# A change to a kernel

A Trainium2 kernel in raw Bass. Each change is traced through the code before it is run; then its result is given, and at the end why.

## The inputs

From the reference program:

~~~python
kernel_name = 'mk_gnn_ffn_d1_gnn_r8_933d51'
~~~

The reference program's inputs, by name, type and shape:

~~~text
x: float32 [1250, 512]
src: int32 [20000]
dst: int32 [20000]
L0_gnn_W_self: float32 [512, 512]
L0_gnn_W_neigh: float32 [512, 512]
L0_gnn_b: float32 [512]
L0_ffn_w_gate: float32 [1408, 512]
L0_ffn_w_up: float32 [1408, 512]
L0_ffn_w_down: float32 [512, 1408]
~~~

## The kernel

This version passes the check below. Parts that the changes do not touch are left out, as marked.

~~~python
from contextlib import ExitStack
import concourse.bass as bass
from concourse import mybir
F32 = mybir.dt.float32
F32R = mybir.dt.float32r
BF16 = mybir.dt.bfloat16
U16 = mybir.dt.uint16
I32 = mybir.dt.int32
# ... lines 9 to 15 stand in the diff
Q_EPS = 1e-5
SLOPE = 0.01
def gnn_ffn(nc, x, src, dst, w_self, w_neigh, bias, w_gate, w_up, w_down, out):
    N, D = x.shape
    E = src.shape[0]
    F = w_gate.shape[0]
    TP = 125
    NT = N // TP
    KD = D // P
    NF = F // P
# ... lines 26 to 40 stand in the diff
    CW = 512
    base = 17408
# ... lines 43 to 49 stand in the diff
        base += -(-size // 32) * 32
    assert base <= 229368, base
    used = {"small": 0}
    def place(name, shape, dt, region, offset=0):
        return nc.alloc_sbuf_tensor_at(name, shape, dt, offset=at[region] + offset)
    def small(name, shape, dt):
        width = {F32: 4, F32R: 4, I32: 4, BF16: 2, U16: 2}[dt]
        for n in shape[1:]:
            width *= n
        o = used["small"]
        used["small"] = o + -(-width // 32) * 32
        assert used["small"] <= 13184, 0
        return place(name, shape, dt, "small", o)
    x_sb = place("x_sb", [TP, NT, D], F32, "x")
    tq_gu = place("tq_gu", [P, 2 * NF, D], BF16, "tq_gu")
    tq_d = place("tq_d", [P, KD, F], BF16, "tq_d")
    xnT = place("xnT", [P, NT, D], F32, "xz")
# ... lines 67 to 79 stand in the diff
    e_i = place("e_i", [P, 4, P], I32, "a")
    e_f = place("e_f", [P, 4, P], F32, "a", 4 * P * 4)
    x1_hi = place("x1_hi", [P, NT, KD, TQ], F32R, "w")
    x1_lo = place("x1_lo", [P, NT, KD * P], F32R, "xz")
    h_slots = 4
    h_hi = place("h_hi", [P, h_slots, CW], F32R, "y")
    h_lo = place("h_lo", [P, h_slots, CW], F32R, "y", h_slots * CW * 4)
    g_acc = place("g_acc", [P, 2, CW], F32, "y", 8 * CW * 4)
    u_acc = place("u_acc", [P, 2, CW], F32, "y", 10 * CW * 4)
    sg = place("sg", [P, 2, CW], F32, "y", 12 * CW * 4)
    hh = place("hh", [P, 2, CW], F32, "y", 14 * CW * 4)
# ... lines 91 to 95 left out
    assert 16 * CW * 4 <= at["a"] - at["y"] and NT * KD * TQ * 4 <= at["y"] - at["w"]
    ident = small("ident", [P, P], F32)
    ident_b = small("ident_b", [P, P], BF16)
    ones = small("ones", [P, P], F32)
    ones_r = small("ones_r", [P, 2], F32R)
    eps = small("eps", [P, 1], F32)
    iota = small("iota", [P, 512], U16)
    win0 = small("win0", [P, NCP], F32)
    dst_f = small("dst_f", [P, NCP], F32)
    src_hi = small("src_hi", [P, NCP], F32)
# ... lines 106 to 112 stand in the diff
    nscale = small("nscale", [P, 132], F32)
    thr = small("thr", [P, 132], F32)
    bn = small("bn", [P, NT, 6], F32)
    mv = small("mv", [P, NT, 2], F32)
    sd = small("sd", [P, NT], F32)
    rs = small("rs", [P, NT], F32)
    rdeg = small("rdeg", [P, NT], F32)
    ss = small("ss", [P, NT], F32)
    nrm = small("nrm", [P, NT], F32)
    inv = small("inv", [P, NT], F32)
# ... lines 123 to 131 left out
    with ExitStack() as ctx:
        bank = [ctx.enter_context(nc.psum_tensor(f"bank{i}", [P, 512], F32)) for i in range(8)]
        def bf(i):
            return bank[i][:, :].bitcast(BF16)
        def sem(name):
            return ctx.enter_context(nc.semaphore(name))
        const_done = sem("const_done")
        edges_in = sem("edges_in")
        LN_GROUPS = [(0, 1), (1, 2), (2, 4), (4, NT)]
        x_in = [sem(f"x_in{a}") for a, _ in LN_GROUPS]
        w_neigh_in = sem("w_neigh_in")
        w_self_in = sem("w_self_in")
        bias_in = sem("bias_in")
        raw_in = [sem(f"raw_in{i}") for i in range(RAWS)]
        out_done = sem("out_done")
        prep = sem("prep")
        edges_T = sem("edges_T")
# ... lines 149 to 157 left out
        yhi_done = sem("yhi_done")
        ylo_done = sem("ylo_done")
        z_out = sem("z_out")
        z_done = sem("z_done")
# ... lines 162 to 167 stand in the diff
        scales = sem("scales")
        nscales = sem("nscales")
        ternary = sem("ternary")
        SLOTS = 8 * NT
        FIRST = 6
        def chunks_in(slot):
# ... lines 174 to 185 stand in the diff
        for w in (w_gate, w_up):
            for f in range(NF):
                loads.append((w[f * P:(f + 1) * P, :], KD))
        down_loads = [(2, 4), (2, 8), (3, 0), (3, 4), (3, 8), (2, 0)] + [(o, f) for o in (0, 1) for f in (0, 4, 8)]
# ... lines 190 to 194 left out
        assert (2 * NF + 4) * P * 2 >= SBS * SB * P * 2
        job_load = [(l, i) for l, (_, n) in enumerate(loads) for i in range(n)]
        JOBS = len(job_load)
# ... lines 198 to 216 left out
        GB, GC = 50, 32
# ... lines 218 to 228 left out
        hsum = sem("hsum")
# ... lines 230 to 242 left out
        xlo_done = sem("xlo_done")
        NL = len(loads) - LOADS1
        def down_jobs(n):
            lo, hi = (LOADS1 + max(0, min(NL, 3 * i // 2)) for i in (n, n + 1))
# ... lines 247 to 323 left out
        def hh_of(u):
            return (hh[:, u % 2, :] if u < NU - 1 else bank[7])[:, 0:width(u)]
        def took_sem(u, what):
            return act_took if by_act(u, what) else dve_took
        def bank_of(u, what):
            return bank[RING[index[u, what] % len(RING)]]
        def nodes_of(u):
            a, b = CT[UNITS[u][1]]
            return slice(a * TQ, b * TQ)
        def job_of(u, what):
            f, k = UNITS[u][0], int(what[1])
# ... lines 335 to 342 stand in the diff
                        cs = bass.ds(q * GC, GC)
                        dve.drain()
                        nc.vector.tensor_scalar(tmp[:, 0:GC], dst_f[:, cs], blk0[:, bass.ds(k, 1)], None, ALU.subtract)
                        dve.drain()
                        nc.vector.tensor_scalar(win0[:, 0:GC], tmp[:, 0:GC], 0.0, None, ALU.is_ge)
                        dve.drain()
                        nc.vector.scalar_tensor_tensor(out=win0[:, 0:GC], in0=tmp[:, 0:GC], scalar=float(GB - 1),
                                                       in1=win0[:, 0:GC], op0=ALU.is_le, op1=ALU.mult)
                        nc.vector.scalar_tensor_tensor(out=key[:, 0:GC], in0=src_hi[:, cs], scalar=float(GB),
                                                       in1=tmp[:, 0:GC], op0=ALU.mult, op1=ALU.add)
# ... lines 353 to 361 left out
                        for j in range(GC):
                            dve.wait_ge(gen_used, 1 + done + j)
                            nc.vector.tensor_scalar(src_gen[:, 0:TP], iota[:, 0:TP], tmp[:, j:j + 1], None, ALU.is_equal)
                            nc.vector.tensor_scalar(hot_gen[:, 0:NT * GB], iota[:, 0:NT * GB], key[:, j:j + 1], None,
                                                    ALU.is_equal).then_inc(gen_hot, 1)
                    dve.wait_ge(gen_used, 1 + (k + 1) * (GQ * GC))
                    for s in range(NT):
                        last = nc.vector.tensor_scalar(a_t[:, s, bass.ds(k * GB, GB)], bank[7][0:TP, s * GB:(s + 1) * GB],
                                                       1.0, None, ALU.mult)
                    last.then_inc(gen_out, 1)
# ... lines 372 to 375 left out
        def degree_row(c):
            a, b = DEG[c]
            n = (b - a) * TP + (b - a) % 2
            for s in range(NT):
                last = nc.tensor.matmul(bank[7][0:2, 0:n], ones_r[0:TP, :], a_t[:, s, a * TP:a * TP + n],
                                        start=s == 0, stop=s == NT - 1)
            return last
        def degree_columns(c):
            a, b = DEG[c]
            for t in range(a, b):
                last = nc.tensor.matmul(bank[7][0:TP, DEG_COL + t:DEG_COL + t + 1], deg_row[0:1, (t - a) * TP:(t - a + 1) * TP],
                                        ones[0:1, 0:1], start=True, stop=True, skip_group_check=True)
            return last
        def general_pe(pe, any_outside):
            with pe.If(any_outside):
                pe.wait_ge(deg_row_out, 2)
                pe.sem_inc(gen_used, 1)
                with pe.Fori(0, GK) as k:
# ... lines 394 to 398 left out
                    with pe.Fori(1, GQ) as q:
                        for j in range(GC):
                            pe.wait_ge(gen_hot, (k * GQ + q) * GC + j + 1)
                            nc.tensor.matmul(bank[7][0:TP, 0:NT * GB], src_gen[:, 0:TP], hot_gen[:, 0:NT * GB],
                                             start=False, stop=False, skip_group_check=True).then_inc(gen_used, 1)
                pe.wait_ge(gen_out, 1 + GK)
                for c in range(2):
                    degree_row(c).then_inc(gen_sum, 1)
                    pe.wait_ge(gen_taken, c + 1)
                    last = degree_columns(c)
                last.then_inc(gen_sum, 1)
        block = ctx.enter_context(nc.Block())
        @block.sync
        def _(sp):
            def load_x(g):
                a, b = LN_GROUPS[g]
                rows = x[a * TP:b * TP, :].rearrange("(t p) d -> p t d", p=TP)
                sp.dma_start(x_sb[0:112, a:b, :], rows[0:112]).then_inc(x_in[g], 16)
                sp.dma_start(x_sb[112:TP, a:b, :], rows[112:TP]).then_inc(x_in[g], 16)
            load_x(0)
            sp.dma_start(w_sb[:, :, 0:D], w_neigh.rearrange("(k p) n -> p k n", p=P)).then_inc(w_neigh_in, 16)
            sp.wait_ge(const_done, 1)
            for i, v in enumerate((src, dst)):
                sp.dma_start(e_i[:, 2 * i, :], v[0:P * P].rearrange("(c e) -> c e", e=P)).then_inc(edges_in, 16)
                n = E // P - P
                sp.dma_start(e_i[0:n, 2 * i + 1, :], v[P * P:(P + n) * P].rearrange("(c e) -> c e", e=P)).then_inc(edges_in, 16)
                sp.dma_start(e_i[n:n + 1, 2 * i + 1, 0:E - (P + n) * P],
                             v[(P + n) * P:E].rearrange("(c e) -> c e", c=1)).then_inc(edges_in, 16)
            load_x(1)
            sp.dma_start(w_sb[:, :, D:2 * D], w_self.rearrange("(k p) n -> p k n", p=P)).then_inc(w_self_in, 16)
            load_x(2)
            load_x(3)
            sp.dma_start(bias_b[:, :], bias.rearrange("(a n) -> a n", a=1).to_broadcast([P, D])).then_inc(bias_in, 16)
            for l, (w, n) in enumerate(loads):
                if l >= RAWS:
                    sp.wait_ge(ternary, load_end[l - RAWS])
                sp.dma_start(raw[:, l % RAWS, 0:n * P], w).then_inc(raw_in[l % RAWS], 16)
            for t, what in pieces:
                if what == "O":
                    if by_act(t, what):
                        sp.wait_ge(d_added, added[t, what])
                    else:
                        sp.wait_ge(dve_took, took[t, what])
                    sp.dma_start(out[t * TP:t * TP + 112, :], x_sb[0:112, t, :]).then_inc(out_done, 16)
                    if out_of[t] != NU - 1:
                        sp.dma_start(out[t * TP + 112:(t + 1) * TP, :], x_sb[112:TP, t, :]).then_inc(out_done, 16)
            sp.wait_ge(out_done, 32 * NT)
        @block.gpsimd
        def _(pool):
            nc.gpsimd.memset(e_i[:], -1).then_inc(const_done, 1)
            nc.gpsimd.memset(ident[:], 1.0).then_inc(const_done, 1)
            nc.gpsimd.memset(ident_b[:], 1.0).then_inc(const_done, 1)
            pool.wait_ge(const_done, 3)
# ... lines 452 to 459 stand in the diff
                           allow_small_or_imprecise_dtypes=True).then_inc(const_done, 1)
# ... lines 461 to 466 stand in the diff
                nc.gpsimd.tensor_scalar(thr[:, js], absum[:, js], 0.5 / P, 0.5 * Q_EPS, ALU.mult, ALU.add).then_inc(scales, 1)
# ... lines 468 to 474 stand in the diff
            for l in range(LOADS1, len(loads)):
                scales_of(l)
            nc.gpsimd.tensor_scalar(nscale[:], absum[:], 1.0 / P, Q_EPS, ALU.mult, ALU.add).then_inc(nscales, 1)
            def add_down(u, what):
# ... lines 479 to 483 left out
                to = acc[:, int(what[1]), nodes_of(u)]
                nc.gpsimd.tensor_tensor(to, to, d_one[:, o, slot, 0:width(u)], ALU.add).then_inc(d_added, 1)
            for n in range(NU + LAG):
                if 1 <= n < NU:
# ... lines 488 to 493 left out
                    nc.gpsimd.tensor_tensor(hh[:, u % 2, 0:w], sg[:, u % 2, 0:w], u_acc[:, u % 2, 0:w], ALU.mult).then_inc(h_done, 1)
                if (n - LAG, "D1") in added:
                    add_down(n - LAG, "D1")
                if 1 <= n < NU:
# ... lines 498 to 502 left out
                    nc.gpsimd.tensor_tensor(h_lo[:, u % h_slots, 0:w], hh[:, u % 2, 0:w], h_hi[:, u % h_slots, 0:w].bitcast(F32),
                                            ALU.subtract).then_inc(hlo_done, 1)
                if (n - LAG, "D3") in added:
                    add_down(n - LAG, "D3")
                for p in added:
                    if p[1] == "O" and turn_of[p] == n:
                        o, slot = stage[p]
                        pool.wait_ge(act_took, took[p])
                        nc.gpsimd.tensor_tensor(x_sb[:, p[0], :], x_sb[:, p[0], :], d_one[0:TP, o, slot, 0:D],
                                                ALU.add).then_inc(d_added, 1)
        @block.scalar
        def _(act):
            def layernorm_root(g, ready, var, sdev, done):
                a, b = g
                act.wait_ge(ready, b)
# ... lines 518 to 524 stand in the diff
            def batches_in(slot):
                cs = chunks_in(slot + 3)
                return [c // SB for c in cs if c % SB == 0]
            def abs_of(j):
                l, i = job_load[j]
                act.wait_ge(raw_in[l % RAWS], 16 * (l // RAWS + 1))
                if i == 0 and l >= MAGS:
                    act.wait_ge(ternary, load_end[l - MAGS])
                if j == JOBS1:
                    act.wait_ge(rdeg_done, 1)
                nc.scalar.activation(mag_of(j), raw_of(j), ACT.Abs, accum_out=absum[:, j:j + 1]).then_inc(abs_done, 1)
            def degree_out(c):
                n = (DEG[c][1] - DEG[c][0]) * TP
                act.wait_ge(deg_rows, c + 1)
                nc.scalar.activation(deg_row[:, 0:n], bank[7][0:2, 0:n], ACT.Copy).then_inc(deg_row_out, 1)
            act.wait_ge(const_done, 11)
# ... lines 541 to 547 stand in the diff
                    nc.scalar.activation(nrm[:, 0:1], eps[:], ACT.Sqrt)
                    layernorm_root(LN_GROUPS[0], stats, mv, sd, root)
                    act.wait_ge(xn_T, 1)
                    nc.scalar.activation(xnT[:, 0, 0:KD * TP], bank[3][:, 0:KD * TP], ACT.Copy).then_inc(xnT_done, 1)
# ... lines 552 to 556 left out
                if i == 6 and t < NT:
                    act.wait_ge(y_ready, t + 1)
                    nc.scalar.activation(y_hi[:, t, :], bank[4 + t % 2][0:TP, :], ACT.Copy).then_inc(yhi_done, 1)
                if i == 2 and 1 <= t <= NT:
                    act.wait_ge(z_ready, t)
                    nc.scalar.activation(z[:, t - 1, :], bank[6][0:TP, :], ACT.Copy).then_inc(z_out, 1)
                if i == 5 and t + 1 < NT:
                    act.wait_ge(xn_T, t + 2)
                    nc.scalar.activation(xnT[:, t + 1, 0:KD * TP], bank[3][:, 0:KD * TP], ACT.Copy).then_inc(xnT_done, 1)
                if slot < SLOTS:
# ... lines 567 to 578 stand in the diff
                act.wait_ge(stats1, t + 1)
                nc.scalar.activation(sd1[0:TP, t:t + 1], mv1[0:TP, t:t + 1, 1], ACT.Sqrt, bias=eps[0:TP, :]).then_inc(root1, 1)
            def normalize1(t):
                act.wait_ge(rstd1, 2 * t + 2)
# ... lines 583 to 586 left out
            def x1_high(t):
                act.wait_ge(x1n_T, t + 1)
                if t == 8:
                    act.wait_ge(ternary, JOBS)
                nc.scalar.activation(x1_hi[:, t, :, :].rearrange("p k s -> p (k s)"), x1_bank(t)[:, 0:KD * TQ],
                                     ACT.Copy).then_inc(xhi_done, 1)
            def ternary_out(f, down):
# ... lines 594 to 599 left out
                else:
                    nc.scalar.activation(t_d[:, t_slot[f], :], bf(7)[:, 0:D], ACT.Sign).then_inc(t_done, 1)
            for n in range(NT):
# ... lines 603 to 608 left out
                nc.scalar.activation(bank[3][0:TP, :], z[:, n, :], ACT.Square, accum_out=ss[0:TP, n:n + 1]).then_inc(squares, 1)
# ... lines 610 to 688 left out
        def _(dve):
            steps = [0]
            def link(ins):
                steps[0] += 1
                ins.then_inc(prep, 1)
                dve.wait_ge(prep, steps[0])
            def normalize(t):
                if t >= 2:
                    dve.wait_ge(xn_T, t - 1)
                nc.vector.tensor_scalar(xn[0:TP, t % 2, :], x_sb[:, t, :], mv[0:TP, t, 0:1], rs[0:TP, t:t + 1],
                                        ALU.subtract, ALU.mult).then_inc(normed, 1)
# ... lines 700 to 711 left out
            def ternary_of(j):
                dve.wait_ge(scales, job_load[j][0] + 1)
                nc.vector.scalar_tensor_tensor(out=tq_of(j), in0=mag_of(j), scalar=thr[:, j:j + 1], in1=raw_of(j),
                                               op0=ALU.is_gt, op1=ALU.mult).then_inc(ternary, 1)
            dve.wait_ge(const_done, 11)
            nc.vector.tensor_copy(ones_r[:], ones[:, 0:2]).then_inc(prep, 1)
            steps[0] += 1
            statistics(LN_GROUPS[0])
            reciprocals(0)
            normalize(0)
            dve.wait_ge(edges_in, 96)
            nc.vector.tensor_copy(e_f[:], e_i[:]).then_inc(prep, 1)
# ... lines 724 to 747 stand in the diff
                    statistics(LN_GROUPS[2])
                if slot == 7:
                    reciprocals(2)
                if slot == 10:
# ... lines 752 to 756 left out
                if i == 2 and 1 <= t <= NT:
                    dve.wait_ge(yhi_done, t)
                    if t - 1 == NT - MAGS:
                        dve.wait_ge(ternary, JOBS1)
                    nc.vector.tensor_tensor(y_lo[:, t - 1, :], bank[4 + (t - 1) % 2][0:TP, :],
                                            y_hi[:, t - 1, :].bitcast(F32), ALU.subtract).then_inc(ylo_done, 1)
                if slot < SLOTS:
                    for c in chunks_in(slot + 1):
                        if c % SB == 0:
                            b, n = c // SB, min(SB, NC - c)
                            dve.wait_ge(src_wide, b + 1)
# ... lines 768 to 776 stand in the diff
            def inverse_degrees(a, b, columns, step):
                dve.wait_ge(deg_ready, columns)
                nc.vector.tensor_scalar(rs[0:TP, a:b], bank[7][0:TP, DEG_COL + a:DEG_COL + b], 1.0, None, ALU.max).then_inc(rdeg_done, 1)
                dve.wait_ge(rdeg_done, step + 1)
                nc.vector.reciprocal(rdeg[0:TP, a:b], rs[0:TP, a:b]).then_inc(rdeg_done, 1)
                dve.wait_ge(rdeg_done, step + 2)
            inverse_degrees(0, DEG[1][1], 2, 0)
            def neighbour_sum(t):
                dve.wait_ge(n_ready, t + 1)
                dve.wait_ge(z_done, t + 1)
                nc.vector.scalar_tensor_tensor(out=z[:, t, :], in0=bank[4 + t % 2][0:TP, :], scalar=rdeg[0:TP, t:t + 1],
                                               in1=z[:, t, :], op0=ALU.mult, op1=ALU.add).then_inc(hsum, 1)
            def leak(t):
                dve.wait_ge(hsum, t + 1)
                nc.vector.scalar_tensor_tensor(out=z[:, t, :], in0=z[:, t, :], scalar=SLOPE, in1=z[:, t, :],
                                               op0=ALU.mult, op1=ALU.max).then_inc(leaky, 1)
            def residual(t, between=None):
# ... lines 794 to 800 left out
                nc.vector.scalar_tensor_tensor(out=x_sb[:, t, :], in0=z[:, t, :], scalar=inv[0:TP, t:t + 1],
                                               in1=x_sb[:, t, :], op0=ALU.mult, op1=ALU.add).then_inc(x1_done, 1)
# ... lines 803 to 833 left out
            def take(u, what):
                w, k, j = width(u), int(what[1]), job_of(u, what)
                to = {"G": g_acc[:, u % 2, 0:w], "U": u_acc[:, u % 2, 0:w], "D": acc[:, k, nodes_of(u)]}[what[0]]
# ... lines 837 to 858 left out
            for n in range(NU + LAG):
                for what in TURN:
# ... lines 861 to 865 left out
                    if n == NU - 1 and what == "U3":
# ... lines 867 to 869 left out
                        nc.vector.tensor_tensor(hh_of(n), sg_of(n), u_acc[:, n % 2, 0:width(n)], ALU.mult).then_inc(h_done, 1)
# ... lines 871 to 878 left out
                for t, what in pieces:
                    if what == "O" and n == turn_of[t, what] and not by_act(t, what):
                        dve.wait_ge(piece_ready, index[t, what] + 1)
                        nc.vector.tensor_tensor(x_sb[:, t, :], bank_of(t, what)[0:TP, :], x_sb[:, t, :],
                                                ALU.add).then_inc(dve_took, 1)
        @block.tensor
        def _(pe):
            def transpose_xn(t, ready, to, done, n=TP):
                pe.wait_ge(ready, t + 1)
                for k in range(KD):
                    last = nc.tensor.transpose(to[:, k * n:(k + 1) * n], xn[0:n, t % 2, k * P:(k + 1) * P], ident[0:n, 0:n])
# ... lines 890 to 908 stand in the diff
                t, i = divmod(slot, 8)
                if i == 0:
                    pe.wait_ge(xnT_done, t + 1)
# ... lines 912 to 919 stand in the diff
                    pe.wait_ge(z_out, t)
                if slot == 4:
                    pe.wait_ge(w_self_in, 16)
                if slot == 1:
# ... lines 924 to 933 stand in the diff
                                        start=k == 0, stop=k == KD - 1)
                if k == KD - 1:
                    last.then_inc(z_ready if half else y_ready, 1)
                if i == 4 and t + 1 < NT:
                    transpose_xn(t + 1, normed, bank[3], xn_T)
                for c in chunks_in(slot):
# ... lines 940 to 946 stand in the diff
                    pe.wait_ge(deg_row_out, c + 1)
                    degree_columns(c).then_inc(deg_ready, 1)
            def ternary_in(f, down):
                pe.wait_ge(ternary, JOBS if down else JOBS1)
                if not down:
                    for a in range(2):
                        for k in range(KD):
                            last = nc.tensor.transpose(bf(7)[:, a * D + k * P:a * D + (k + 1) * P],
                                                       tq_gu[:, a * NF + f, k * P:(k + 1) * P], ident_b[:])
                else:
                    for o in range(KD):
                        last = nc.tensor.transpose(bf(7)[:, o * P:(o + 1) * P], tq_d[:, o, f * P:(f + 1) * P], ident_b[:])
# ... lines 959 to 965 stand in the diff
                    if n == 0:
                        pe.wait_ge(ylo_done, s + 1)
                    for y in (y_hi, y_lo):
                        last = nc.tensor.matmul(bank[4 + n % 2][0:TP, :], a_t[:, s, n * TP:(n + 1) * TP], y[:, s, :],
# ... lines 970 to 976 stand in the diff
                    pe.wait_ge(deg_row_out, 3)
                    degree_columns(2).then_inc(deg_ready, 1)
                if 3 <= n:
                    t = n - 3
                    if t >= 2:
                        pe.wait_ge(xlo_done, t - 1)
# ... lines 983 to 986 left out
            def through_bank7(e):
# ... lines 988 to 990 left out
                else:
                    pe.wait_ge(xlo_done, through7[i - 1][1] + 1)
                if e[0] == "T":
                    ternary_in(e[1], e[2])
                else:
                    transpose_xn(e[1], normed1, bank[7], x1n_T, TQ)
            for i, (u, what) in enumerate(pieces):
                if i >= len(RING):
# ... lines 999 to 1005 stand in the diff
                    pe.wait_ge(dve_took, took[v, "D0"])
                    for o in range(1, KD):
                        if by_act(v, f"D{o}"):
                            pe.wait_ge(d_added, added[v, f"D{o}"])
                    for k in range(KD):
                        last = nc.tensor.transpose(bank_of(u, what)[0:TP, k * P:(k + 1) * P], acc[:, k, u * TQ:u * TQ + TP], ident[:])
                    last.then_inc(piece_ready, 1)
                    continue
# ... lines 1014 to 1016 left out
                if what == "G0":
                    if f == 0:
                        pe.wait_ge(xlo_done, b)
# ... lines 1020 to 1025 left out
                if what[0] == "D":
                    w = t_d[:, t_slot[f], k * P:(k + 1) * P]
                    to = bank_of(u, what)[:, 0:width(u)]
                    parts = (h_hi[:, u % h_slots, 0:width(u)], h_lo[:, u % h_slots, 0:width(u)])
                else:
                    w = t_gu[:, t_slot[f], int(what[0] == "U"), k * P:(k + 1) * P]
                    to = bank_of(u, what)[:, 0:width(u)].rearrange("p (t s) -> p t s", s=TQ)
                    parts = (x1_hi[:, a:b, k, :], x1_lo[:, a:b, k * TQ:(k + 1) * TQ])
                for h in range(2):
                    last = nc.tensor.matmul(to, w, parts[h], start=h == 0, stop=h == 1)
# ... lines 1036 to 1054 left out
~~~

## The check

Each version is built for the chip and then run in the instruction-level simulator with its race detector on. The run must end, and the outputs must be finite and agree with the reference within bounds. A version can fail by a data race, a semaphore race, a deadlock, NaN or inf, wrong values, a read of memory that it has not written, or a refusal by the build. The simulator fills memory that was never written with NaN and refuses most reads of bytes that still belong to an earlier tile.

## Change 1, to the kernel above

~~~diff
--- before.py
+++ after.py
@@ -9,7 +9,7 @@
 ALU = mybir.AluOpType
 ACT = mybir.ActivationFunctionType
 P = 128
-WIN = 40
+WIN = 50
 ROUND = 12582912.0
 LN_EPS = 1e-5
 NORM_EPS = 1e-12
@@ -26,15 +26,21 @@
     NC = -(-E // P)
     NCP = 160
     EPD = E // N
-    STEP = P // EPD
-    LEAD = (WIN - STEP) // 2
-    NB = -(-N // WIN)
-    assert (N, D, E, F) == (TP * NT, 512, EPD * N, 1408) and NC == 157 and WIN % STEP == 0
-    HOT = 5
+    SC = 5
+    NB = 1 + NC // SC
+    LASTB = N - WIN
+    WINS = [(0, 14), (4, 22), (11, 31), (18, 40), (24, 50)]
+    WINS_0 = [(0, 14), (4, 30)]
+    WINS_N = [(8, 31), (17, 38), (26, 45), (35, 50), (45, 50)]
+    HOTW = NT * max(b - a for a, b in WINS)
+    assert (N, D, E, F) == (TP * NT, 512, EPD * N, 1408) and NC == 157 == 2 + SC * (NB - 1) and NT * WIN <= 512
+    HOT = 7
     RW = 4 * P
     RAWS = 4
     DEG = [(0, 3), (3, 6), (6, NT)]
     DEG_SLOT = [36, 57]
+    DEG_BLOCKS = [11, 20]
+    CHECK, FLAG = 20, 27
     DEG_COL = 500
     TQ = 126
     CT = [(0, 3), (3, 6), (6, NT)]
@@ -43,7 +49,7 @@
     at = {}
     for name, size in (
         ("x", NT * D * 4), ("tq_gu", 2 * NF * D * 2), ("tq_d", KD * F * 2), ("xz", NT * D * 4), ("raw", RAWS * RW * 4),
-        ("w", KD * 2 * D * 4), ("hot", HOT * NT * WIN * 2 + 96), ("y", 2 * NT * D * 4), ("a", NT * N * 4),
+        ("w", KD * 2 * D * 4), ("hot", 4096), ("y", 2 * NT * D * 4), ("a", NT * N * 4),
         ("xn", 2 * D * 4), ("small", 13184),
     ):
         at[name] = base
@@ -67,13 +73,29 @@
     z = place("z", [TP, NT, D], F32, "xz")
     raw = place("raw", [P, RAWS, RW], F32, "raw")
     w_sb = place("w_sb", [P, KD, 2 * D], F32, "w")
-    hot_dst = place("hot_dst", [P, HOT, NT * WIN], BF16, "hot")
+    hot_dst = place("hot_dst", [P, HOT, HOTW], BF16, "hot")
+    assert HOT * HOTW * 2 <= 4096
     SB, SBS = 8, 3
     hot_src = place("hot_src", [P, SBS, SB, P], BF16, "tq_d")
     MAGS = 2
     mag_early = place("mag_early", [P, MAGS, RW], F32, "y", (2 * NT - MAGS) * D * 4)
     mag_late = place("mag_late", [P, MAGS, RW], F32, "hot")
-    assert RW == D and MAGS * RW * 4 <= HOT * NT * WIN * 2 + 96
+    assert RW == D and MAGS * RW * 4 <= 4096
+    wide = [NT * (b - a) for a, b in WINS]
+    offs = [SBS * SB * P * 2] + [9472 + sum(-(-2 * n // 32) * 32 for n in wide[1:j]) for j in range(1, SC)]
+    iota_w = [place(f"iota_w{j}", [P, wide[j]], U16, "tq_d", offs[j]) for j in range(SC)]
+    assert offs[0] + 2 * wide[0] <= 6656 and offs[-1] + 2 * wide[-1] <= KD * F * 2
+    row19, row20, row21 = (i * D * 2 for i in (19, 20, 21))
+    win_lo = place("win_lo", [P, NCP], F32, "tq_gu", row19)
+    win_hi = place("win_hi", [P, NCP], F32, "tq_gu", row20)
+    rel = place("rel", [P, NCP], F32, "tq_gu", row21)
+    base_f = place("base_f", [P, NB], F32, "tq_gu", row19 + 640)
+    base_i = place("base_i", [P, NB], I32, "tq_gu", row19 + 768)
+    gap_w = place("gap_w", [P, NB - 1], F32, "tq_gu", row20 + 640)
+    least = place("least", [P, NB - 1], F32, "tq_gu", row20 + 768)
+    gap = place("gap", [P, NB - 1], F32, "tq_gu", row21 + 640)
+    gap_ok = place("gap_ok", [P, NB - 1], F32, "tq_gu", row21 + 768)
+    inside = place("inside", [P, 2], F32, "tq_gu", row21 + 896)
     y_hi = place("y_hi", [TP, NT, D], F32R, "y")
     y_lo = place("y_lo", [TP, NT, D], F32R, "y", NT * D * 4)
     a_t = place("a_t", [TP, NT, N], F32R, "a")
@@ -106,7 +128,6 @@
     src_lo = small("src_lo", [P, NCP], F32)
     key = small("key", [P, NCP], F32)
     tmp = small("tmp", [P, NCP], F32)
-    inside = small("inside", [P, 1], F32)
     flag = small("flag", [P, 1], I32)
     bias_b = small("bias_b", [P, D], F32)
     absum = small("absum", [P, 132], F32)
@@ -162,6 +183,10 @@
         src_wide = sem("src_wide")
         hot_made = sem("hot_made")
         hot_used = sem("hot_used")
+        zeroed = sem("zeroed")
+        rows_set = sem("rows_set")
+        checked = sem("checked")
+        joined = sem("joined")
         block_done = sem("block_done")
         block_out = sem("block_out")
         abs_done = sem("abs_done")
@@ -174,12 +199,14 @@
             def upto(s):
                 return 0 if s < FIRST else min(NC, -(-NC * (s - FIRST + 1) // (SLOTS - FIRST)))
             return range(upto(slot - 1), upto(slot))
+        first_chunk = [0] + [2 + SC * (k - 1) for k in range(1, NB)]
+        last_chunk = [c - 1 for c in first_chunk[1:]] + [NC - 1]
         def window(c):
-            k, off = divmod(STEP * c - LEAD, WIN)
-            parts = [(k, off, 0, WIN - off), (k + 1, 0, WIN - off, off)]
-            return [p for p in parts if 0 <= p[0] < NB and p[3]]
-        first_chunk = [min(c for c in range(NC) if any(p[0] == k for p in window(c))) for k in range(NB)]
-        last_chunk = [max(c for c in range(NC) if any(p[0] == k for p in window(c))) for k in range(NB)]
+            k = max(k for k in range(NB) if first_chunk[k] <= c)
+            return k, *(WINS_0 if k == 0 else WINS_N if k == NB - 1 else WINS)[c - first_chunk[k]]
+        def chunk_used(c):
+            k = window(c)[0]
+            return (block_done, k + 1) if c == last_chunk[k] else (hot_used, c + 1 - k)
         def blocks_ending(slot):
             return [k for k in range(NB) if last_chunk[k] in chunks_in(slot)]
         loads = []
@@ -335,8 +362,8 @@
             return {"G": KD * f + k, "U": KD * (NF + f) + k, "D": 2 * KD * NF + down_order.index((k, f))}[what[0]]
         def general_dve(dve, any_outside):
             with dve.If(any_outside):
-                dve.wait_ge(block_out, NB)
-                dve.wait_ge(hot_used, NC - 1)
+                dve.wait_ge(block_out, NB - 1)
+                dve.wait_ge(block_done, NB)
                 dve.sem_inc(gen_out, 1)
                 with dve.Fori(0, GK) as k:
                     with dve.Fori(0, GQ) as q:
@@ -452,8 +479,7 @@
             for m in (ident, ident_b):
                 nc.gpsimd.affine_select(out=m[:], in_=m[:], compare_op=ALU.is_equal, fill=0.0, base=0,
                                         pattern=[[-1, P]], channel_multiplier=1).then_inc(const_done, 1)
-            nc.gpsimd.iota(win0[:], pattern=[[STEP, NCP]], base=-LEAD, channel_multiplier=0,
-                           allow_small_or_imprecise_dtypes=True).then_inc(const_done, 1)
+            nc.gpsimd.memset(win0[:], 0.0).then_inc(const_done, 1)
             nc.gpsimd.iota(iota[:], pattern=[[1, 512]], base=0, channel_multiplier=0,
                            allow_small_or_imprecise_dtypes=True).then_inc(const_done, 1)
             nc.gpsimd.iota(blk0[:], pattern=[[GB, GK]], base=0, channel_multiplier=0,
@@ -461,6 +487,27 @@
             nc.gpsimd.memset(ones[:], 1.0).then_inc(const_done, 1)
             nc.gpsimd.memset(eps[:], LN_EPS).then_inc(const_done, 1)
             nc.gpsimd.memset(xn[:], 0.0).then_inc(const_done, 1)
+            for j, (lo, hi) in enumerate(WINS):
+                nc.gpsimd.iota(iota_w[j][:], pattern=[[WIN, NT], [1, hi - lo]], base=lo, channel_multiplier=0,
+                               allow_small_or_imprecise_dtypes=True).then_inc(rows_set, 1)
+            nc.gpsimd.memset(a_t[:, :, LASTB:N].bitcast(F32), 0.0).then_inc(zeroed, 1)
+            nc.gpsimd.memset(base_f[:, 0:1], 0.0).then_inc(zeroed, 1)
+            nc.gpsimd.memset(base_f[:, NB - 1:NB], float(LASTB)).then_inc(zeroed, 1)
+            for k, wins in ((0, WINS_0), (NB - 1, WINS_N)):
+                for j, (lo, hi) in enumerate(wins):
+                    c = first_chunk[k] + j
+                    nc.gpsimd.memset(win_lo[:, c:c + 1], float(lo)).then_inc(rows_set, 1)
+                    nc.gpsimd.memset(win_hi[:, c:c + 1], float(hi - 1)).then_inc(rows_set, 1)
+            for j, (lo, hi) in enumerate(WINS):
+                cs = slice(first_chunk[1] + j, first_chunk[NB - 1], SC)
+                nc.gpsimd.memset(win_lo[:, cs], float(lo)).then_inc(rows_set, 1)
+                nc.gpsimd.memset(win_hi[:, cs], float(hi - 1)).then_inc(rows_set, 1)
+            nc.gpsimd.memset(gap_w[:], WIN - 1.0).then_inc(rows_set, 1)
+            nc.gpsimd.memset(least[:], 0.0).then_inc(rows_set, 1)
+            pool.wait_ge(rows_set, SC + 2 * (len(WINS_0) + len(WINS_N) + SC) + 2)
+            nc.gpsimd.memset(gap_w[:, 0:1], WINS_0[-1][1] - 1.0).then_inc(rows_set, 1)
+            for c, k in enumerate(DEG_BLOCKS):
+                nc.gpsimd.memset(least[:, k - 1:k], DEG[c][1] * TP + 1.0).then_inc(rows_set, 1)
             def scales_of(l):
                 js = slice(load_end[l] - loads[l][1], load_end[l])
                 pool.wait_ge(abs_done, load_end[l])
@@ -468,7 +515,7 @@
             for l in range(LOADS1):
                 scales_of(l)
             pool.wait_ge(bias_in, 16)
-            pool.wait_ge(block_out, NB)
+            pool.wait_ge(joined, NB - 1)
             for t in range(NT):
                 pool.wait_ge(z_out, t + 1)
                 nc.gpsimd.tensor_tensor(z[:, t, :], z[:, t, :], bias_b[0:TP, :], ALU.add).then_inc(z_done, 1)
@@ -518,7 +565,7 @@
                 nc.scalar.activation(sdev[0:TP, a:b], var[0:TP, a:b, 1], ACT.Sqrt, bias=eps[0:TP, :]).then_inc(done, 1)
             def spread_src(b):
                 if b >= SBS:
-                    act.wait_ge(hot_used, SB * (b - SBS + 1))
+                    act.wait_ge(*chunk_used(SB * (b - SBS + 1) - 1))
                 n = min(SB, NC - SB * b)
                 nc.scalar.activation(hot_src[:, b % SBS, 0:n, 0:TP],
                                      src_lo[:, SB * b:SB * b + n, None].to_broadcast([P, n, TP]), ACT.Copy).then_inc(src_wide, 1)
@@ -541,7 +588,12 @@
             for slot in range(SLOTS + 8):
                 t, i = divmod(slot, 8)
                 if slot == FIRST - 3:
-                    act.wait_ge(prep, 6)
+                    act.wait_ge(prep, 5)
+                if slot == FIRST + 1:
+                    act.wait_ge(prep, 9)
+                    _, bases = nc.values_load_multi_w_load_instructions(
+                        base_i[0:1, :], engines=[act.engine], min_val=0, max_val=LASTB,
+                        skip_runtime_bounds_check_because="base_f is clamped to 0..LASTB on the chip")
                 for b in batches_in(slot):
                     spread_src(b)
                 if slot == 0:
@@ -567,12 +619,17 @@
                     for j in jobs_in(slot, 6):
                         abs_of(j)
                     for k in blocks_ending(slot):
+                        if k == NB - 1:
+                            continue
                         act.wait_ge(block_done, k + 1)
-                        n = min(WIN, N - k * WIN)
-                        nc.scalar.activation(
-                            a_t[:, :, k * WIN:k * WIN + n],
-                            bank[k % 3][0:TP, 0:NT * WIN].rearrange("p (s d) -> p s d", d=WIN)[:, :, 0:n],
-                            ACT.Copy).then_inc(block_out, 1)
+                        if k == 0:
+                            act.wait_ge(zeroed, 3)
+                            to, cols = a_t[:, :, 0:WINS_0[-1][1]], slice(0, WINS_0[-1][1])
+                        else:
+                            act.wait_ge(block_out, k)
+                            to, cols = a_t[:, :, 1:N][:, :, bass.ds(bases[k], WIN - 1)], slice(1, WIN)
+                        nc.scalar.activation(to, bank[k % 3][0:TP, 0:NT * WIN].rearrange("p (s d) -> p s d", d=WIN)[:, :, cols],
+                                             ACT.Copy).then_inc(block_out, 1)
                     if slot - 1 in DEG_SLOT:
                         degree_out(DEG_SLOT.index(slot - 1))
             def root_of(t):
@@ -724,24 +781,56 @@
             steps[0] += 1
             statistics(LN_GROUPS[1])
             dve.wait_ge(edges_T, 1)
-            srcs, dsts = bank[5][:, 0:NCP], bank[5][:, NCP:2 * NCP]
-            nc.vector.tensor_copy(dst_f[:], dsts).then_inc(prep, 1)
-            steps[0] += 1
+            srcs, dsts, firsts = (bank[5][:, i * NCP:(i + 1) * NCP] for i in range(3))
             link(nc.vector.tensor_scalar(tmp[:], srcs, (TP - 1) / 2, 1.0 / TP, ALU.subtract, ALU.mult))
             link(nc.vector.tensor_scalar(src_hi[:], tmp[:], ROUND, ROUND, ALU.add, ALU.subtract))
             link(nc.vector.scalar_tensor_tensor(out=src_lo[:], in0=src_hi[:], scalar=-float(TP), in1=srcs, op0=ALU.mult, op1=ALU.add))
-            link(nc.vector.tensor_tensor(tmp[:], dst_f[:], win0[:], ALU.subtract))
-            link(nc.vector.tensor_scalar(key[:], tmp[:], 0.0, None, ALU.is_ge))
-            link(nc.vector.scalar_tensor_tensor(out=win0[:], in0=tmp[:], scalar=float(WIN - 1), in1=key[:], op0=ALU.is_le,
-                                                op1=ALU.mult, accum_out=inside[:]))
-            link(nc.vector.scalar_tensor_tensor(out=key[:], in0=src_hi[:], scalar=float(WIN), in1=tmp[:], op0=ALU.mult, op1=ALU.add))
-            link(nc.vector.scalar_tensor_tensor(out=tmp[:], in0=key[:], scalar=1.0, in1=win0[:], op0=ALU.add, op1=ALU.mult))
-            link(nc.vector.tensor_scalar(key[:], tmp[:], 1.0, None, ALU.subtract))
+            dve.wait_ge(zeroed, 3)
+            link(nc.vector.tensor_scalar(base_f[:, 1:NB - 1], firsts[:, first_chunk[1]:first_chunk[NB - 1]:SC], float(LASTB), 0.0,
+                                         ALU.min, ALU.max))
+            nc.vector.tensor_copy(rel[:, 0:first_chunk[1]], dsts[:, 0:first_chunk[1]]).then_inc(prep, 1)
+            steps[0] += 1
+            link(nc.vector.tensor_tensor(rel[:, first_chunk[1]:NC].rearrange("p (k j) -> p k j", j=SC),
+                                         dsts[:, first_chunk[1]:NC].rearrange("p (k j) -> p k j", j=SC),
+                                         base_f[:, 1:NB, None].to_broadcast([P, NB - 1, SC]), ALU.subtract))
+            nc.vector.tensor_copy(base_i[:], base_f[:]).then_inc(prep, 1)
+            steps[0] += 1
+            link(nc.vector.scalar_tensor_tensor(out=key[:, 0:NC], in0=src_hi[:, 0:NC], scalar=float(WIN), in1=rel[:, 0:NC],
+                                                op0=ALU.mult, op1=ALU.add))
+            link(nc.vector.tensor_copy(dst_f[:], dsts))
+            assert steps[0] == 11
             reciprocals(1)
             normalize(1)
-            dve.wait_ge(edges_T, 2)
-            link(nc.vector.tensor_scalar(flag[:], bank[5][:, 2 * NCP:2 * NCP + 1], float(E), None, ALU.is_lt))
-            any_outside = dve.value_load(flag[0:1, 0:1])
+            dve.wait_ge(rows_set, SC)
+            def check_windows():
+                dve.wait_ge(rows_set, SC + 2 * (len(WINS_0) + len(WINS_N) + SC) + 5)
+                cs = slice(0, first_chunk[NB - 2])
+                link(nc.vector.tensor_tensor(win_lo[:, 0:NC], rel[:, 0:NC], win_lo[:, 0:NC], ALU.subtract))
+                link(nc.vector.tensor_tensor(win_hi[:, 0:NC], win_hi[:, 0:NC], rel[:, 0:NC], ALU.subtract))
+                link(nc.vector.tensor_tensor(rel[:, 0:2], base_f[:, 1:2].to_broadcast([P, 2]), dst_f[:, 0:2], ALU.subtract))
+                cs = slice(first_chunk[1], first_chunk[NB - 2])
+                link(nc.vector.tensor_tensor(rel[:, cs].rearrange("p (k j) -> p k j", j=SC),
+                                             base_f[:, 2:NB - 1, None].to_broadcast([P, NB - 3, SC]),
+                                             dst_f[:, cs].rearrange("p (k j) -> p k j", j=SC), ALU.subtract))
+                cs = slice(0, first_chunk[NB - 2])
+                link(nc.vector.tensor_tensor(win_hi[:, cs], win_hi[:, cs], rel[:, cs], ALU.min))
+                link(nc.vector.tensor_tensor(win_lo[:, 0:NC], win_lo[:, 0:NC], win_hi[:, 0:NC], ALU.min))
+                link(nc.vector.tensor_scalar(win_hi[:, 0:NC], win_lo[:, 0:NC], 0.0, None, ALU.is_ge))
+                link(nc.vector.scalar_tensor_tensor(out=win_lo[:, 0:NC], in0=win_lo[:, 0:NC], scalar=0.0, in1=win_hi[:, 0:NC],
+                                                    op0=ALU.is_ge, op1=ALU.mult, accum_out=inside[:, 0:1]))
+                link(nc.vector.tensor_tensor(gap[:], base_f[:, 0:NB - 1], gap_w[:], ALU.add))
+                link(nc.vector.tensor_tensor(gap[:], gap[:], base_f[:, 1:NB], ALU.subtract))
+                link(nc.vector.tensor_tensor(least[:], base_f[:, 1:NB], least[:], ALU.subtract))
+                link(nc.vector.tensor_scalar(gap_ok[:], gap[:], 0.0, None, ALU.is_ge))
+                nc.vector.scalar_tensor_tensor(out=gap[:], in0=least[:], scalar=0.0, in1=gap_ok[:], op0=ALU.is_ge, op1=ALU.mult,
+                                               accum_out=inside[:, 1:2]).then_inc(checked, 1)
+            def join(k):
+                dve.wait_ge(block_done, k + 1)
+                dve.wait_ge(block_out, k)
+                cols = slice(0, 1) if k < NB - 1 else slice(WINS_N[0][0], WIN)
+                to = a_t[:, :, bass.ds(bases[k], 1)] if k < NB - 1 else a_t[:, :, LASTB + WINS_N[0][0]:N]
+                nc.vector.tensor_tensor(to, bank[k % 3][0:TP, 0:NT * WIN].rearrange("p (s d) -> p s d", d=WIN)[:, :, cols],
+                                        to.bitcast(F32), ALU.add).then_inc(joined, 1)
             for slot in range(SLOTS + 8):
                 t, i = divmod(slot, 8)
                 if slot == 5:
@@ -768,9 +857,28 @@
                             nc.vector.tensor_tensor(hot_src[:, b % SBS, 0:n, 0:TP], iota[:, None, 0:TP].to_broadcast([P, n, TP]),
                                                     hot_src[:, b % SBS, 0:n, 0:TP], ALU.is_equal)
                         if c >= HOT:
-                            dve.wait_ge(hot_used, c - HOT + 1)
-                        nc.vector.tensor_scalar(hot_dst[:, c % HOT, :], iota[:, 0:NT * WIN], key[:, c:c + 1], None,
-                                                ALU.is_equal).then_inc(hot_made, 1)
+                            dve.wait_ge(*chunk_used(c - HOT))
+                        k, lo, hi = window(c)
+                        numbers, to = iota_w[c - first_chunk[k]][:] if 0 < k < NB - 1 else None, hot_dst[:, c % HOT, 0:NT * (hi - lo)]
+                        if numbers is None:
+                            numbers = iota[:, 0:NT * WIN].rearrange("p (s d) -> p s d", d=WIN)[:, :, lo:hi]
+                            to = to.rearrange("p (s d) -> p s d", d=hi - lo)
+                        nc.vector.tensor_scalar(to, numbers, key[:, c:c + 1], None, ALU.is_equal).then_inc(hot_made, 1)
+                if slot == FIRST + 2:
+                    dve.wait_ge(prep, 9)
+                    _, bases = nc.values_load_multi_w_load_instructions(
+                        base_i[0:1, :], engines=[dve.engine], min_val=0, max_val=LASTB,
+                        skip_runtime_bounds_check_because="base_f is clamped to 0..LASTB on the chip")
+                for k in blocks_ending(slot - 2):
+                    if k:
+                        join(k)
+                if slot == CHECK:
+                    check_windows()
+                if slot == FLAG:
+                    dve.wait_ge(edges_T, 2)
+                    nc.vector.tensor_scalar(flag[:], bank[7][:, 0:1], float(E + P * (NB - 1)), None, ALU.is_lt).then_inc(checked, 1)
+                    dve.wait_ge(checked, 2)
+                    any_outside = dve.value_load(flag[0:1, 0:1])
                 for j in jobs_in(slot, 10):
                     ternary_of(j)
             general_dve(dve, any_outside)
@@ -890,19 +998,16 @@
                 last.then_inc(done, 1)
             def add_chunk(c):
                 pe.wait_ge(hot_made, c + 1)
-                parts = window(c)
-                for k, d0, w0, n in parts:
-                    if c == first_chunk[k] and k >= 3:
-                        pe.wait_ge(block_out, k - 2)
-                    last = nc.tensor.matmul(
-                        bank[k % 3][0:TP, 0:NT * WIN].rearrange("p (s d) -> p s d", d=WIN)[:, :, d0:d0 + n],
-                        hot_src[:, c // SB % SBS, c % SB, 0:TP],
-                        hot_dst[:, c % HOT, :].rearrange("p (s d) -> p s d", d=WIN)[:, :, w0:w0 + n],
-                        start=c == first_chunk[k], stop=c == last_chunk[k], skip_group_check=True)
-                    if c == last_chunk[k]:
-                        last.then_inc(block_done, 1)
-                    elif (k, d0, w0, n) == parts[-1]:
-                        last.then_inc(hot_used, 1)
+                k, lo, hi = window(c)
+                if c == first_chunk[k] and k >= 3:
+                    pe.wait_ge(block_out, k - 2)
+                    if k > 3:
+                        pe.wait_ge(joined, k - 3)
+                nc.tensor.matmul(bank[k % 3][0:TP, 0:NT * WIN].rearrange("p (s d) -> p s d", d=WIN)[:, :, lo:hi],
+                                 hot_src[:, c // SB % SBS, c % SB, 0:TP],
+                                 hot_dst[:, c % HOT, 0:NT * (hi - lo)].rearrange("p (s d) -> p s d", d=hi - lo),
+                                 start=c == first_chunk[k], stop=c == last_chunk[k],
+                                 skip_group_check=True).then_inc(block_done if c == last_chunk[k] else hot_used, 1)
             pe.wait_ge(const_done, 11)
             transpose_xn(0, normed, bank[3], xn_T)
             for slot in range(SLOTS):
@@ -912,8 +1017,7 @@
                     if t == 0:
                         pe.wait_ge(w_neigh_in, 16)
                     if t == 1:
-                        pe.wait_ge(prep, 13)
-                        any_outside = pe.value_load(flag[0:1, 0:1])
+                        pe.wait_ge(prep, 11)
                     if t >= 2:
                         pe.wait_ge(ylo_done, t - 1)
                 if i == 4 and t >= 1:
@@ -924,10 +1028,18 @@
                     pe.wait_ge(prep, 2)
                     for e, (rows, col) in enumerate(((P, 0), (32, P), (P, NCP), (32, NCP + P))):
                         last = nc.tensor.transpose(bank[5][:, col:col + rows], e_f[0:rows, e, :], ident[0:rows, 0:rows])
+                    for e, (rows, col) in enumerate(((P, 2 * NCP), (32, 2 * NCP + P))):
+                        last = nc.tensor.matmul(bank[5][:, col:col + rows], e_f[0:rows, 2 + e, 0:1].to_broadcast([rows, P]),
+                                                ident[0:rows, 0:rows], start=True, stop=True)
                     last.then_inc(edges_T, 1)
-                if slot == 5:
-                    pe.wait_ge(prep, 9)
-                    nc.tensor.matmul(bank[5][:, 2 * NCP:2 * NCP + 1], ones[:], inside[:], start=True, stop=True).then_inc(edges_T, 1)
+                if slot == CHECK + 3:
+                    pe.wait_ge(checked, 1)
+                    for i in range(2):
+                        last = nc.tensor.matmul(bank[7][:, 0:1], ones[:], inside[:, i:i + 1], start=i == 0, stop=i == 1)
+                    last.then_inc(edges_T, 1)
+                if slot == FLAG + 4:
+                    pe.wait_ge(checked, 2)
+                    any_outside = pe.value_load(flag[0:1, 0:1])
                 k, half = i % 4, i // 4
                 to = bank[6 if half else 4 + t % 2]
                 last = nc.tensor.matmul(to[0:TP, :], xnT[:, t, k * TP:(k + 1) * TP], w_sb[:, k, half * D:(half + 1) * D],
@@ -940,7 +1052,8 @@
                     add_chunk(c)
                 if slot in DEG_SLOT:
                     c = DEG_SLOT.index(slot)
-                    pe.wait_ge(block_out, -(-(DEG[c][1] * TP + 1) // WIN))
+                    pe.wait_ge(block_out, DEG_BLOCKS[c])
+                    pe.wait_ge(joined, DEG_BLOCKS[c] - 1)
                     degree_row(c).then_inc(deg_rows, 1)
                 if slot - 3 in DEG_SLOT:
                     c = DEG_SLOT.index(slot - 3)
@@ -959,7 +1072,8 @@
                 last.then_inc(t_ready, 1)
             general_pe(pe, any_outside)
             for n in range(NT):
-                pe.wait_ge(block_out, min(NB, -(-(n + 1) * TP // WIN)))
+                if n == 0:
+                    pe.wait_ge(joined, NB - 1)
                 if n >= 2:
                     pe.wait_ge(hsum, n - 1)
                 for s in range(NT):
@@ -970,7 +1084,6 @@
                                                 start=s == 0 and y is y_hi, stop=s == NT - 1 and y is y_lo)
                 last.then_inc(n_ready, 1)
                 if n == 0:
-                    pe.wait_ge(block_out, NB)
                     pe.wait_ge(rdeg_done, 1)
                     degree_row(2).then_inc(deg_rows, 1)
                 if n == 1:
@@ -999,7 +1112,7 @@
                     old = pieces[i - len(RING)]
                     pe.wait_ge(took_sem(*old), took[old])
                 else:
-                    pe.wait_ge(*{2: (block_out, NB), 6: (z_out, NT), 0: (xlo_done, 7), 1: (xlo_done, 6), 4: (hsum, NT - 1),
+                    pe.wait_ge(*{2: (joined, NB - 1), 6: (z_out, NT), 0: (xlo_done, 7), 1: (xlo_done, 6), 4: (hsum, NT - 1),
                                  3: (squares, NT), 5: (hsum, NT)}[RING[i]])
                 if what == "O":
                     v = out_of[u]
~~~

### Trace

1. Hunks in order.
- WIN 40→50; new windows, SC, NB, HOT 7, DEG_BLOCKS, CHECK, FLAG.
- Region "hot" is 4096 bytes; `iota_w` in "tq_d"; `win_lo`, `rel`, `base_f`, `base_i`, `gap`, `inside` in "tq_gu" rows 19 to 21.
- `inside` leaves "small". Semaphores zeroed, rows_set, checked, joined are added.
- `window` gives one part per chunk; `chunk_used` is new; the general path waits on block_out and block_done.
- Pool: memset of `win0`, iotas, zeroing of `a_t[:, :, LASTB:N]`, window limits; z waits on joined.
- ACT: base registers, block copy at a dynamic column.
- DVE: new prep chain, check_windows, join, flag.
- PE: `firsts` matmuls into bank 5, flag matmul in bank 7, new add_chunk, moved waits.

2. Sizes. The old assert `MAGS * RW * 4 <= HOT * NT * WIN * 2 + 96` needs 4096, so 400·NT + 96 gives NT = 10, N = 1250. E is 20000 with EPD 16, NC 157, NB = 1 + 31 = 32, and 2 + 5·31 = 157. NT·WIN = 500 ≤ 512. HOTW = 260 and 7·260·2 = 3640 ≤ 4096. `iota_w`: 6144 + 280 = 6424 ≤ 6656; then 9472, 9856, 10272, 10720, ending 11240 ≤ 11264. "hot" stays 4096, so the total does not grow.

3. Are the aliased tables overwritten early? `base_f` is 640..768 of row 19, `base_i` 768..896, and rows are 1024 bytes. Row 19 of tq_gu is job 76 onwards. jobs_in is left out, but the last reader of these tables is the slot 23 matmul on `inside`, and the flag at slot 27 follows it. The end of `iota_w` versus the down jobs turns on LOADS1, which is left out. The zeroed columns of `a_t` begin at byte 4800, past `e_f`, which ends at 4096.

4. Does prep count correctly? ones_r 1, e_f 2, tmp 3, src_hi 4, src_lo 5, base_f 6, rel 7 and 8, base_i 9, key 10, dst_f 11. ACT takes src_lo at 5 and bases at 9; PE overwrites bank 5 at slot 8 after 11. The assert of 11 holds. `firsts` fills columns 320..479 of bank 5, inside 512, and products with an identity give the dst values on all partitions. Slice 2:152:5 has 30 entries, matching `base_f[:, 1:31]`.

5. Pool counts. rows_set: 5 + 2·(2+5+5) + 2 = 31, then one gap_w and two least make 34, which is 5 + 24 + 5. zeroed reaches 3 before DVE writes `base_f`. win columns 0..1, 2..151 and 152..156 are all set. const_done still reaches 11, one iota being exchanged for one memset.

6. Hot ring. For a non-last chunk c of block k, hot_used has c + 1 − k; chunk 6 is last of block 1, so chunk 7 gives 8 − 2 = 6: non-last chunks 0,2,3,4,5,7 are six. A last chunk waits block_done k + 1. The reader of a reused slot is covered.

7. Could joining deadlock? Chunks per slot are about 2.12 (slot 6 takes 0..2, slot 7 3..4, slot 8 5..6). Block 1 ends at slot 8; DVE joins it at slot 10. PE opens block 4 with chunk 17, at slot 14 (ceil(157·8/74) = 17, and slot 14 takes 17..19), waiting block_out 2 and joined 1. DVE slot 10 does not need slot 14. Block 31 ends at slot 79 and is joined at slot 81 of 88. PE slot 23 needs `checked` from DVE slot 20, and DVE slot 27 needs PE slot 23. No cycle.

8. Column values. Copy k writes base+1..base+49, join k adds column base; sorted destinations leave only the shared first node to add. Copy k−1 precedes join k through `dve.wait_ge(block_out, k)`. Join 31 covers 1208..1249 on zeros or copy 30. degree_row reads columns 0..375 after block_out 11 and joined 10, and `least` demands base_11 ≥ 376; for c = 1, up to 750 with base_20 ≥ 751. The flag threshold 20000 + 128·31 equals the sum of both `inside` columns when all is well.

9. PSUM contents. Block windows cover 0..49 in union, block 0 covers 0..29, the last 8..49, exactly what is read; later chunks accumulate or overwrite by the written bits, the first having `start`.

10. Who reads bank k%3, and in what order? ACT: `act.wait_ge(block_done, k + 1)`, `act.wait_ge(block_out, k)`, then the Copy from `bank[k % 3]`, incrementing block_out to k + 1. DVE join: `dve.wait_ge(block_done, k + 1)`, `dve.wait_ge(block_out, k)`, then tensor_tensor from the same `bank[k % 3][0:TP]`. For k = 1 both need block_done 2 and block_out 1; neither needs block_out 2. Copy 1 and join 1 are both free to start. The same holds for k = 1 to 30; for 31 ACT skips.

11. Does another wait order that pair? DVE reaches the join two slots later, which is program position, not a dependency. src_wide, yhi_done and xnT_done come from ACT, but only at some slots, and the slot 8 copy is issued after that slot's earlier ACT work. Between it and DVE slot 10, DVE's yhi_done for t = 0 stems from ACT slot 6, before copy 1. Nothing printed orders copy 1 before join 1. The Trainium skill's PSUM page says any two different engines on one bank × quadrant at once raise PSUM_COLLISION, ScalarE read against VectorE read included, disjoint columns included. The bytes in `a_t` themselves are disjoint (base against base+1 onwards), but at register addresses.

12. Reuse of the bank by PE is closed by block_out k−2 and joined k−3 at block k.  The open pair is step 10's alone.

13. Weighing. Counts, sizes, coverage and liveness hold. The unordered ACT and DVE reads of one PSUM bank stand on every block from 1 to 30. Whether the detector treats two reads of a bank as a conflict, or the two dynamic `a_t` writes as overlapping, is the remaining doubt. Forecast: a race, with a pass the main alternative, in which case the riskiest access is the join's column, closed by `dve.wait_ge(block_out, k)`.

Verdict before the run: it fails with a data race (chance of passing: 46 in 100).

### Result

The version failed with a data race.

~~~text
PsumBankConflict: PSUM bank conflict (core 0): DVE READ(bank1) and the earlier Activation READ(bank1) both use PSUM bank 1, partitions 0-31, and nothing orders them: the earlier instruction is Activation instruction #16 and engine DVE is only synchronized with Activation instructions through #12.
Prior Instruction I-882 : ACT Activation out=[dt.float32r@a_t_77_set:R[Activation_tmp_880][[12500, 125], [1250, 10], [1, 49]]] in=[dt.float32@bank1_set+1:[[512, 125], [50, 10], [1, 49]], 0, 1, 0] func=ActivationFunctionType.Copy  update:S[block_out]++1
Current Instruction I-2428 : DVE TensorTensor out=[dt.float32r@a_t_77_set:R[DVE_tmp_2431][[12500, 125], [1250, 10]]] in=[dt.float32@bank1_set:[[512, 125], [50, 10]], dt.float32@a_t_77_set:R[DVE_tmp_2431][[12500, 125], [1250, 10]]] op=AluOpType.add  update:S[joined]++1
~~~

## Trying a fix

Step 10 found it, and step 11 the missing order: in bank1, I-882 is ACT's copy 1 (from column +1) and I-2428 is DVE's join 1. The join must wait for copy k itself; block 31 has none, so its count stays at NB - 1.

~~~diff
--- before.py
+++ after.py
@@ -827,5 +827,5 @@
             def join(k):
                 dve.wait_ge(block_done, k + 1)
-                dve.wait_ge(block_out, k)
+                dve.wait_ge(block_out, min(k + 1, NB - 1))
                 cols = slice(0, 1) if k < NB - 1 else slice(WINS_N[0][0], WIN)
                 to = a_t[:, :, bass.ds(bases[k], 1)] if k < NB - 1 else a_t[:, :, LASTB + WINS_N[0][0]:N]
~~~

For k from 1 to 30 join k now starts only after copy k has left the bank; join 31 still waits for 31, the highest count. ACT issues copy k two slots before the join and waits for no join, so a cycle is unlikely, though ACT's ternary waits rest partly on left-out lines. The main risk is an a_t conflict: copy k + 1 and join k can stay unordered at register-held columns, which should be disjoint. Chance of passing: 83 in 100.

The patched version stopped with an error in the simulator.

~~~text
RuntimeError: I-4771: start=False matmul into bank4 outside an open accumulation group in that PSUM bank (none started, already stopped, or the data belongs to another group): missing start=True?
~~~

### A second try, on top of the first

The run shows the first fault gone; a second one that it hid now shows. The message names a matmul into bank4 with start=False and no open group. In the tensor block's slot loop, t and i come from divmod(slot, 8). At slot CHECK + 3 = 23 they are 2 and 7, but the added `for i in range(2):` around the flag matmuls leaves i = 1. Then `k, half = i % 4, i // 4` gives 1 and 0 instead of 3 and 1, so `to` is bank[4] instead of bank[6], and start is false. Bank 4's group for t = 2 stopped at slot 19. The z group in bank 6 also loses its last product and its z_ready increment. The flag loop needs its own name; the other printed slot loops keep i.

~~~diff
--- before.py
+++ after.py
@@ -1035,6 +1035,6 @@
                 if slot == CHECK + 3:
                     pe.wait_ge(checked, 1)
-                    for i in range(2):
-                        last = nc.tensor.matmul(bank[7][:, 0:1], ones[:], inside[:, i:i + 1], start=i == 0, stop=i == 1)
+                    for v in range(2):
+                        last = nc.tensor.matmul(bank[7][:, 0:1], ones[:], inside[:, v:v + 1], start=v == 0, stop=v == 1)
                     last.then_inc(edges_T, 1)
                 if slot == FLAG + 4:
~~~

With i left at 7, slot 23 again issues the product for k = 3, half = 1 into bank 6 and closes its group, so z_ready counts on. The name v is not read elsewhere in the printed slot loop. No count or space changes. What remains are faults after slot 23 that neither run reached: the window flag, the a_t columns at register addresses, and the tables shared with later jobs, whose left-out bounds cannot be recounted. Chance of passing: 80 in 100.

The patched version passed the check.

The pass confirms both mends together; nothing ran the renaming alone, and the patched version was not run on a chip. Each patch cures its fault: join k now depends on copy k, and slot 23 issues its own product again. The overlap of copy k with join k in one bank is given up. For k above 3, `pe.wait_ge(block_out, k - 2)` is now implied by the wait on `joined`. ACT's copy k names no join in its waits, but through `block_done` it rests on join k - 3 for k above 3; that join is an earlier one, so it closes no cycle.

## Why change 1 failed

Two faults stood. For the first, the deciding rule is the Trainium skill's PSUM page: a ScalarE read and a VectorE read of one bank and quadrant collide, disjoint columns too. Before the change ACT alone evacuated each block's bank, so no second reader needed ordering. By that page a chip is harmed if the reads overlap: error status 1004 and mostly wrong read data. That is not run.

For the second, a Python loop rebinds its name in the enclosing function, so an inner `for i` changes every later use of `i` in that pass of the slot loop. Before the change, slot 23 had no such loop, and its `w_sb` product used i = 7. The simulator refuses a matmul without start, and without the `skip_group_check=True` that the chunk matmuls have, where no group is open. The PSUM page says that hardware does not guard this: such a matmul adds where the written-bit is set and overwrites where it is clear, with no error.

The trace in hindsight. Step 10 decided the race, with step 11 ruling out other orders; the cause is right.

Step 7, "No cycle", is false, and so is step 13's "Counts, sizes, coverage and liveness hold", as to counts and liveness. The rebound i of slot 23 also leaves `z_ready` one short for t = 2. At slot 28 PE waits `z_out` 3, which needs `z_ready` 3, now raised only at PE slot 31: a hang that the `RuntimeError` came before, so it was not run.

The same stray matmul writes bank 4 again after `y_ready` 3, and nothing printed makes it wait for ACT's `y_hi` copy of that bank at slot 22, so step 12's "The open pair is step 10's alone" is false as well.

The result settles the first half of step 13's doubt: the detector counts two reads of a bank. The patch orders copy k before join k in `a_t` too, so of the other half the pass shows only that copy k + 1 and join k, where still unordered at register addresses, raise no conflict. Step 3 rested partly on the left-out LOADS1.

To carry over. When a change lets a second engine access a PSUM bank and quadrant that another engine already uses, even if both only read, check that one access is ordered after the other's completion, not merely both after the same producer. Also check that an added loop does not rebind an index used further down the body.
